# A change to a kernel

A Trainium2 kernel in raw Bass. Each change is traced through the code before it is run; then its result is given, and at the end why.

## The inputs

From the reference program:

~~~python
kernel_name = 'mk_conv_seq_d4_conv_nchw512_r4_0f64cb'
~~~

The reference program's inputs, by name, type and shape:

~~~text
x: float32 [8, 128, 32, 32]
L0_conv_gn_w: float32 [128]
L0_conv_gn_b: float32 [128]
L0_conv_qkv_w: float32 [384, 128]
L0_conv_qkv_b: float32 [384]
L0_conv_proj_w: float32 [128, 128]
L0_conv_proj_b: float32 [128]
L1_conv_gamma: float32 [128]
L1_conv_beta: float32 [128]
L1_conv_w_qkv: float32 [384, 128]
L1_conv_b_qkv: float32 [384]
L1_conv_w_proj: float32 [128, 128]
L1_conv_b_proj: float32 [128]
L2_conv_gn_gamma: float32 [128]
L2_conv_gn_beta: float32 [128]
L2_conv_wq: float32 [128, 128]
L2_conv_bq: float32 [128]
L2_conv_wk: float32 [128, 128]
L2_conv_bk: float32 [128]
L2_conv_wv: float32 [128, 128]
L2_conv_bv: float32 [128]
L2_conv_wp: float32 [128, 128]
L2_conv_bp: float32 [128]
L3_conv_gamma: float32 [128]
L3_conv_beta: float32 [128]
L3_conv_wq: float32 [128, 128]
L3_conv_bq: float32 [128]
L3_conv_wk: float32 [128, 128]
L3_conv_bk: float32 [128]
L3_conv_wv: float32 [128, 128]
L3_conv_bv: float32 [128]
L3_conv_wo: float32 [128, 128]
L3_conv_bo: float32 [128]
~~~

## The kernel

This version passes the check below. Parts that the changes do not touch are left out, as marked.

~~~python
from contextlib import ExitStack
import concourse.bass as bass
from concourse import mybir
ALU = mybir.AluOpType
ACT = mybir.ActivationFunctionType
AX = mybir.AxisListType
F32 = mybir.dt.float32
BF16 = mybir.dt.bfloat16
F32R = mybir.dt.float32r
P = 128
T = 1024
B = 8
HALF = 512
TILES = T // P
GROUP = 4
# ... lines 16 to 24 stand in the diff
NO = P + 1
NW = NG + NO + 1
def set_up_constants(nc, pool, gmat, ident, ready):
    nc.gpsimd.memset(gmat[:, :], 1.0 / GROUP).then_inc(ready, 1)
# ... lines 29 to 39 left out
def combine_weights(nc, to, wg):
    nc.tensor.matmul(to[:, P:2 * P], wg[:, W_V:W_V + P], wg[:, W_P:W_P + P], start=True, stop=True)
    nc.tensor.matmul(to[:, 2 * P:3 * P], wg[:, W_BV:W_BV + 1].to_broadcast([P, P]), wg[:, W_P:W_P + P], start=True, stop=True)
class Own:
    def __init__(self, eng, sem):
        self.eng, self.sem, self.n = eng, sem, 0
    def mark(self, instruction):
        instruction.then_inc(self.sem, 1)
        self.n += 1
    def wait(self):
        self.eng.wait_ge(self.sem, self.n)
    def done(self, instruction):
        self.mark(instruction)
        self.wait()
    def drain(self):
        self.eng.sem_inc(self.sem, -self.n)
        self.n = 0
def many_heads(nc, ctx0, kept, x, w, bv, out):
    EPS = 1e-5
    NEXT_EPS = 1e-6
# ... lines 60 to 65 stand in the diff
    PAIRS = 2 * B // 2
    BANKS = 3
    STEP = 2 * UNITS
    CONSTS = 6
    def bank(n):
        return n % STEP % BANKS if n % STEP < STEP - 1 else 1
    def last_in_bank(n):
        return next(m for m in range(n - 1, n - 5, -1) if bank(m) == bank(n))
    ctx = ExitStack()
    with ctx:
        def sb(name, shape, dt=F32):
            return ctx.enter_context(nc.sbuf_tensor("h_" + name, shape, dt))
        def psum(name, shape):
# ... lines 79 to 94 stand in the diff
        y = sb("y", [P, T])
# ... lines 96 to 103 stand in the diff
        gs = sb("gs", [P, 2])
        co = sb("co", [P, 6])
        s_ps = [psum(f"s_ps{i}", [P, HALF]) for i in range(BANKS)]
        st_ps = [psum(f"st_ps{i}", [P, HALF]) for i in range(BANKS)]
        pv_ps = psum("pv", [P, HALF])
        misc = psum("misc", [P, HALF])
        misc_bf = misc[:, :].bitcast(BF16)
        consts = sem("consts")
        ones = sem("ones")
        kq_full = sem("kq_full")
        max_done = sem("max_done")
        scores_ready = sem("scores_ready")
        st_ready = sem("st_ready")
        exp_done = sem("exp_done")
# ... lines 118 to 133 left out
        mrow_dma = sem("mrow_dma")
# ... lines 135 to 140 left out
        y_ready = sem("y_ready")
        g_in = sem("g_in")
        rep_dma, load_dma, av_dma, den_dma, copy_dma, store_dma = (
            sem(n) for n in ("rep_dma", "load_dma", "av_dma", "den_dma", "copy_dma", "store_dma"))
# ... lines 145 to 154 stand in the diff
                sp.dma_start(x_in[:, :], row).then_inc(load_dma, 16)
                sp.dma_start(wg[:, 0:columns], w[layer, :, 0:columns]).then_inc(load_dma, 16)
# ... lines 157 to 171 stand in the diff
            sp.wait_ge(load_dma, 48)
            sp.sem_inc(load_dma, -48)
# ... lines 174 to 179 stand in the diff
            sp.sem_inc(y_ready, -1)
            load_g(x[1, :, :], 0)
            sp.wait_ge(load_dma, 48)
            sp.sem_inc(load_dma, -48)
            sp.wait_ge(copy_dma, 16 * B)
            sp.sem_inc(g_in, 1)
            def last_output(row):
                kept["gather"](sp, 1, av_dma)
                sp.dma_start(x_res[:, :], row).then_inc(load_dma, 16)
                sp.wait_ge(av_dma, 16 * 2 * (QUAD + 1))
                sp.sem_inc(av_dma, -16 * 2 * (QUAD + 1))
                sp.sem_inc(av_free, 1)
                sp.dma_start(den[:, :], den_dram.rearrange("h (p t) -> (h p) t", p=CH)).then_inc(den_dma, 16)
# ... lines 193 to 195 left out
            def spread():
                sp.dma_start(rden_dram.rearrange("h (p t) -> (h p) t", p=CH), rden[:, :]).then_inc(den_dma, 16)
                sp.wait_ge(den_dma, 16)
                sp.dma_start(rrep[:, :], rden_dram.rearrange("h (a t) -> h a t", a=1).to_broadcast([HEADS, CH, T])).then_inc(den_dma, 16)
# ... lines 200 to 204 left out
            def body(pair, first=False, last=False):
                for u in range(2):
                    i = 2 * pair + u
                    if first and u == 0:
# ... lines 209 to 218 left out
                    if not (first and u == 0):
# ... lines 220 to 238 left out
            body(0, first=True)
            with sp.Fori(1, PAIRS - 1) as pair:
                body(pair)
            body(PAIRS - 1, last=True)
            sp.wait_ge(av_dma, 16 * (QUAD + 1))
        @block.gpsimd
        def _(pool):
            own = Own(pool, pool_own)
# ... lines 247 to 252 stand in the diff
                own.done(tt(co[:, 4:5], co[:, 1:2], exponent[:, :], ALU.pow))
                own.done(tt(co[:, 2:3], co[:, 4:5], wg[:, W_GAMMA:W_GAMMA + 1], ALU.mult))
                own.done(tt(co[:, 5:6], gs[:, 0:1], co[:, 2:3], ALU.mult))
                own.done(tt(co[:, 3:4], wg[:, W_BETA:W_BETA + 1], co[:, 5:6], ALU.subtract))
                pool.sem_inc(scale_ready, 1)
            def split(n, which):
                pool.wait_ge(evacuated, n)
                split_parts(nc.gpsimd, own, which)
                pool.sem_inc(parts_ready, 1)
            def normalise(n):
                pool.wait_ge(o_in, n)
# ... lines 264 to 278 stand in the diff
            split_max(1, 0)
            pool.sem_inc(nmax_ready, -1)
            own.drain()
            def body(first=False, last=False):
                for u in range(2):
# ... lines 284 to 288 left out
                    if first and u == 0:
# ... lines 290 to 302 left out
            body(first=True)
# ... lines 304 to 307 left out
        def _(dve):
            own = Own(dve, dve_own)
            def statistics(part):
                if part < 2:
                    own.mark(nc.vector.bn_stats(bst[:, part, :], x_in[:, part * HALF:(part + 1) * HALF]))
                elif part == 2:
                    own.wait()
                    own.mark(nc.vector.bn_aggr(mv[:, :], bst[:, :, :]))
                else:
                    own.wait()
                    own.mark(nc.vector.tensor_copy(st2[:, 0:1], mv[:, 0:1]))
                    nc.vector.scalar_tensor_tensor(out=st2[:, 1:2], in0=mv[:, 0:1], scalar=mv[:, 0:1], in1=mv[:, 1:2],
                                                   op0=ALU.mult, op1=ALU.add).then_inc(stats_ready, 1)
            def coefficients(n, eps=EPS, of_next=False):
                dve.wait_ge(misc_for_dve, n)
                own.done(nc.vector.tensor_copy(gs[:, :], misc[:, 0:2]))
                if of_next:
                    own.done(nc.vector.tensor_copy(kept["value_weights"][:, :], misc[:, P:3 * P]))
                dve.sem_inc(misc_dve, 1)
                own.done(nc.vector.scalar_tensor_tensor(out=co[:, 0:1], in0=gs[:, 0:1], scalar=gs[:, 0:1],
                                                        in1=gs[:, 1:2], op0=ALU.mult, op1=ALU.subtract))
                nc.vector.tensor_scalar(co[:, 1:2], co[:, 0:1], -1.0, eps, ALU.mult, ALU.add).then_inc(coef_ready, 1)
            def values(n, par, c, of_next=False):
                dve.wait_ge(misc_for_dve, n)
                if of_next:
                    nc.vector.tensor_tensor(
                        full["v"][:, c * HALF:(c + 1) * HALF].rearrange("p (s c) -> p s c", s=4),
# ... lines 335 to 338 left out
                nc.vector.tensor_tensor(
                    vT[par][:, 4 * c:4 * c + 4, :, 0:CH],
                    misc[:, :].rearrange("p (s h c) -> p s h c", s=4, h=HEADS),
                    bvb[:, :].rearrange("p (a h c) -> p a h c", a=1, h=HEADS).to_broadcast([P, 4, HEADS, CH]),
# ... lines 343 to 346 left out
            def output(n, c, nothing=False):
                dve.wait_ge(misc_for_dve, n)
                if not nothing:
                    own.done(nc.vector.scalar_tensor_tensor(
                        out=y[:, c * HALF:(c + 1) * HALF], in0=misc[:, :], scalar=wo[:, P:P + 1],
# ... lines 352 to 368 stand in the diff
            for part in range(4):
                statistics(part)
            coefficients(1)
            for n, which in enumerate(("k", "q")):
                dve.wait_ge(kq_full, n + 1)
                split_parts(nc.vector, own, which)
# ... lines 375 to 377 left out
            own.done(nc.vector.tensor_tensor(
                vT[0][:, 4:8, :, 0:CH], misc[:, :].rearrange("p (s h c) -> p s h c", s=4, h=HEADS),
                bvb[:, :].rearrange("p (a h c) -> p a h c", a=1, h=HEADS).to_broadcast([P, 4, HEADS, CH]), ALU.add))
# ... lines 381 to 388 stand in the diff
                statistics(part)
            own.wait()
            dve.sem_inc(g_in, -2)
            own.drain()
            def body(first=False, last=False):
                for s in range(4):
                    u = s // 2
                    no_output = first and u == 0
                    for k in range(GROUPS):
                        if s % 2 == 0:
# ... lines 399 to 406 left out
                            if k == V0 + 1:
                                values(base + 2, 1 - u, 0, last and u == 1)
                            if k == V1 + 1:
# ... lines 410 to 422 stand in the diff
                    dve.sem_inc(scores_ready, 4 * LEAD)
                if not last:
                    dve.sem_inc(g_in, -2)
                dve.sem_inc(misc_for_dve, -10)
                dve.sem_inc(den_ready, -2)
                dve.sem_inc(scores_ready, -4 * STEP)
                own.drain()
            body(first=True)
# ... lines 431 to 434 left out
        def _(act):
            own = Own(act, act_own)
            def evacuate(n, which, c, hold=False):
                act.wait_ge(misc_for_act, n)
                bias = wg[:, W_BQ:W_BQ + 1] if which == "q" else wg[:, W_BK:W_BK + 1]
                cols = slice(c * HALF, (c + 1) * HALF)
                own.mark(nc.scalar.activation(full[which][:, cols], misc[:, :], ACT.Identity, bias=bias))
            def leading(which, c):
                cols = slice(c * HALF, (c + 1) * HALF)
                own.mark(nc.scalar.copy(parts[which][:, 0, cols], full[which][:, cols]))
            def normalise(c):
                cols = slice(c * HALF, (c + 1) * HALF)
                nc.scalar.activation(h[:, cols], x_in[:, cols], ACT.Identity, bias=co[:, 3:4],
# ... lines 448 to 460 stand in the diff
            act.wait_ge(scale_ready, 1)
            act.sem_inc(scale_ready, -1)
            normalise(0)
            normalise(1)
            for n, (which, c) in enumerate((("k", 0), ("k", 1), ("q", 0), ("q", 1))):
                evacuate(n + 1, which, c)
                own.wait()
                act.sem_inc(misc_act, 1)
                leading(which, c)
                own.wait()
# ... lines 471 to 476 left out
            def body(first=False, last=False):
                for s in range(4):
                    u, quad = s // 2, s % 2
                    base = 8 * u + 6 * quad
                    order = [MAX1, MAX0] if quad else [K0, K1, MAX1, Q0, Q1, MAX0]
                    if last and s == 3:
                        order = [MAX1]
                    for k in range(GROUPS):
                        g = GROUPS * s + k
                        act.wait_ge(pv_done, g + 1)
                        sums_due = k % TILES == 1 and not (first and g == 1)
                        if sums_due:
                            if k > TILES and quad == 0:
                                if first and u == 0:
                                    act.sem_inc(av_free, 1)
                                act.wait_ge(av_free, u + 1)
                            sums(g - 1, quad if k > TILES else 1 - quad, 0 if k > TILES else 1)
                        for j in range(QUAD):
                            n = QUAD * g + j
                            act.wait_ge(st_ready, n + 1)
                            nc.scalar.activation(probs[g % 2][:, j, :], st_ps[bank(n)][:, :], ACT.Exp,
                                                 scale=1.0 / CH ** 0.5).then_inc(exp_done, 1)
                            if j == 0 and sums_due:
                                own.wait()
                                act.sem_inc(pv_free, 1)
                                if k < TILES:
                                    act.sem_inc(av_ready, 1)
                            if j == 0 and k - 1 in order:
# ... lines 505 to 508 left out
                                else:
                                    own.wait()
                                    act.sem_inc(misc_act, 1)
                            if quad == 0 and not (last and u == 1):
                                if j == 1 and k - 1 in (K0, K1, Q0, Q1):
                                    leading("k" if k - 1 in (K0, K1) else "q", int(k - 1 in (K1, Q1)))
                                if j == 3 and k - 1 in (K1, Q1):
                                    own.wait()
                                    act.sem_inc(evacuated, 1)
                            if j % 2 == 1 and k == K0 - 1 and quad == 0:
# ... lines 519 to 531 left out
                act.sem_inc(pv_done, -4 * GROUPS)
                act.sem_inc(st_ready, -4 * GROUPS * QUAD)
# ... lines 534 to 537 left out
            body(first=True)
# ... lines 539 to 542 left out
            own.done(nc.scalar.copy(av[1][:, HALF:T], pv_ps[:, :]))
        @block.tensor
        def _(pe):
            def project(c, column, ready):
                nc.tensor.matmul(misc[:, :], wg[:, column:column + P], h[:, c * HALF:(c + 1) * HALF],
                                 start=True, stop=True).then_inc(ready, 1)
            def project_values(c, of_next=False):
                weights = kept["value_weights"][:, 0:P] if of_next else wg[:, W_V:W_V + P]
# ... lines 551 to 554 left out
                product.then_inc(misc_for_dve, 1)
            def project_output(c):
                nc.tensor.matmul(misc[:, :], wo[:, 0:P], attn[:, c * HALF:(c + 1) * HALF],
                                 start=True, stop=True).then_inc(misc_for_dve, 1)
# ... lines 559 to 565 stand in the diff
                for j in range(QUAD):
                    product = nc.tensor.matmul(pv_ps[32 * j:32 * j + 32, :], vT[par][:, k % TILES, quad * QUAD + j, :],
# ... lines 568 to 577 stand in the diff
            pe.sem_inc(pv_free, 1)
            pe.wait_ge(consts, 3)
            pe.wait_ge(stats_ready, 1)
            average()
# ... lines 582 to 590 left out
            pe.wait_ge(misc_act, 4)
            project_values(0)
            pe.wait_ge(misc_dve, 2)
# ... lines 594 to 609 stand in the diff
            pe.sem_inc(h_ready, -2)
            pe.sem_inc(misc_act, -4)
            pe.sem_inc(rep_ready, -1)
            pe.wait_ge(max_done, 4 * LEAD - 4)
            pe.sem_inc(max_done, -(4 * LEAD - 4))
            pe.sem_inc(nparts_ready, -1)
            def body(first=False, last=False):
                for s in range(4):
                    u, quad = s // 2, s % 2
                    par = u
                    a, d = 8 * u, 5 * u
                    def products(k):
                        g = GROUPS * s + k
                        pe.wait_ge(exp_done, QUAD * (g + 2))
                        if k % TILES == 0:
                            pe.wait_ge(pv_free, 2 * s + k // TILES + 1)
                        group_products((s if k >= 0 else s - 1) % 4, k % GROUPS).then_inc(pv_done, 1)
                    def in_shared_bank(k):
                        if k == MAX1:
                            if quad == 0:
# ... lines 630 to 636 left out
                        elif k == MAX0:
                            if quad == 0:
# ... lines 639 to 643 left out
                        elif quad == 1:
# ... lines 645 to 670 left out
                        elif k == O0:
                            pe.wait_ge(misc_act, a + 7)
                            if first and u == 0:
# ... lines 674 to 677 left out
                                project_output(0)
                        elif k == O1:
                            pe.wait_ge(misc_dve, d + 4)
                            if first and u == 0:
# ... lines 682 to 716 stand in the diff
                pe.sem_inc(pv_free, -8)
                pe.sem_inc(stats_ready, -2)
                pe.sem_inc(misc_act, -16)
# ... lines 720 to 723 left out
            body(first=True)
# ... lines 725 to 727 left out
            pe.wait_ge(exp_done, QUAD * (4 * GROUPS + 1))
            group_products(3, GROUPS - 1).then_inc(pv_done, 1)
def one_head(nc, ctx0, kept, w, bv, out):
    EPS = 1e-6
    SCALE = float(P) ** -0.5
    HT = TILES // 2
    PAIRS = 2 * B // 2
    BODY = 2 * TILES
    STATS = 3
# ... lines 737 to 741 left out
    def shared_bank(first, last):
        places, number, before = [], {}, {}
        taken = {"act": 0, "dve": 0}
        previous = ("dve", 1)
        for u in range(2):
            chosen = FIRST_PLACES if first and u == 0 else {} if last and u == 1 else PLACES
# ... lines 748 to 756 left out
    with ctx:
        def sb(name, shape, dt=F32):
            return ctx.enter_context(nc.sbuf_tensor("o_" + name, shape, dt))
# ... lines 760 to 763 left out
        q = [sb(f"q{i}", [P, 2, T], F32R) for i in range(2)]
        k = [sb(f"k{i}", [P, 2, T], F32R) for i in range(2)]
        vT = [sb(f"vT{i}", [P, 2, TILES, P], F32R) for i in range(2)]
        full, x_res, wo, attn = kept["full"], kept["x_res"], kept["wo"], kept["attn"]
        probs = [sb(f"probs{i}", [P, T]) for i in range(2)]
        pT = [sb(f"pT{i}", [P, 2, TILES, HALF], F32R) for i in range(2)]
        x_in = sb("x_in", [P, T])
        wg = [sb(f"wg{i}", [P, NW]) for i in range(2)]
        value_weights = kept["value_weights"]
        h = sb("h", [P, T])
        y = sb("y", [P, T])
# ... lines 775 to 781 left out
        nmax = sb("nmax", [P, 2])
# ... lines 783 to 785 left out
        s_ps = [psum(f"s{i}", [P, 2, HALF]) for i in range(2)]
        t_ps = [psum(f"t{i}", [P, HT, P]) for i in range(2)]
        pv_ps = psum("pv", [P, HALF])
        misc = psum("misc", [P, HALF])
# ... lines 790 to 829 left out
        def _(sp):
            def load_weights(par, layer):
                sp.dma_start(wg[par][:, :], w[layer, :, :]).then_inc(w_dma[par], 16)
# ... lines 833 to 836 left out
            sp.wait_ge(rows_dma, 16 * (QUAD + 1))
            sp.dma_start(kept["den"][:, :], kept["den_dram"].rearrange("h (p t) -> (h p) t", p=CH)).then_inc(rows_dma, 16)
            sp.wait_ge(rows_dma, 16 * (QUAD + 2))
            sp.sem_inc(den_ready, 1)
            sp.wait_ge(rden_ready, 1)
            sp.dma_start(kept["rden_dram"].rearrange("h (p t) -> (h p) t", p=CH), kept["rden"][:, :]).then_inc(rows_dma, 16)
            sp.wait_ge(rows_dma, 16 * (QUAD + 3))
            sp.dma_start(kept["rrep"][:, :], kept["rden_dram"].rearrange("h (a t) -> h a t", a=1).to_broadcast([HEADS, CH, T])).then_inc(rows_dma, 16)
            sp.wait_ge(rows_dma, 16 * (QUAD + 4))
            sp.sem_inc(rrep_ready, 1)
            sp.sem_inc(w_used, 1)
            def body(pair, last=False):
                for u in range(2):
                    i = 2 * pair + u
# ... lines 851 to 863 left out
            with sp.Fori(0, PAIRS - 1) as pair:
                body(pair)
            body(PAIRS - 1, last=True)
            for c in range(2):
                sp.wait_ge(y_ready, c + 1)
                cols = slice(c * HALF, (c + 1) * HALF)
# ... lines 870 to 872 left out
        def _(pool):
            own = Own(pool, pool_own)
            nc.gpsimd.tensor_scalar(ident[:, :], kept["ident"][:, :], 1.0, None, ALU.mult).then_inc(consts, 1)
            def coefficients(n, par):
                pool.wait_ge(coef_ready, n)
                tt = nc.gpsimd.tensor_tensor
                own.done(tt(co[:, 4:5], co[:, 1:2], exponent[:, :], ALU.pow))
                own.done(tt(co[:, 2:3], co[:, 4:5], wg[par][:, W_GAMMA:W_GAMMA + 1], ALU.mult))
                own.done(tt(co[:, 5:6], gs[:, 0:1], co[:, 2:3], ALU.mult))
                tt(co[:, 3:4], wg[par][:, W_BETA:W_BETA + 1], co[:, 5:6], ALU.subtract).then_inc(scale_ready, 1)
            def split(source, hi, lo, ready):
                own.done(nc.gpsimd.tensor_copy(hi, source))
                nc.gpsimd.tensor_tensor(lo, source, hi.bitcast(F32), ALU.subtract).then_inc(ready, 1)
# ... lines 886 to 923 left out
        def _(dve):
            own = Own(dve, dve_own)
            def statistics(part):
# ... lines 927 to 929 left out
                own.wait()
                if part == 2:
                    own.mark(nc.vector.bn_aggr(mv[:, :], bst[:, :, :]))
                else:
                    own.done(nc.vector.tensor_copy(st2[:, 0:1], mv[:, 0:1]))
                    nc.vector.scalar_tensor_tensor(out=st2[:, 1:2], in0=mv[:, 0:1], scalar=mv[:, 0:1], in1=mv[:, 1:2],
                                                   op0=ALU.mult, op1=ALU.add).then_inc(stats_ready, 1)
            def coefficients(n):
# ... lines 938 to 941 left out
                nc.vector.tensor_scalar(co[:, 1:2], co[:, 0:1], -1.0, EPS, ALU.mult, ALU.add).then_inc(coef_ready, 1)
# ... lines 943 to 966 left out
            def maximum(n, tile):
                dve.wait_ge(s_ready, n)
                b = tile % 2
                own.done(nc.vector.tensor_reduce(nmax[:, b:b + 1], s_ps[b][:, :, :], AX.XY, ALU.max, negate=True))
                nc.vector.tensor_scalar(bias[:, b:b + 1], nmax[:, b:b + 1], SCALE, None, ALU.mult).then_inc(bias_ready, 1)
# ... lines 972 to 975 left out
            def rests(m):
                for bank in range(2):
                    dve.wait_ge(hi_ready, 2 * m + bank + 1)
                    to = (slice(None), slice(bank * HT, (bank + 1) * HT), slice(m % HT * P, (m % HT + 1) * P))
                    pt = pT[m // HT % 2]
                    nc.vector.tensor_tensor(pt[:, LO, :, :][to], t_ps[bank][:, :, :],
                                            pt[:, HI, :, :][to].bitcast(F32), ALU.subtract).then_inc(t_free, 1)
            def split_rest(n, operand, name):
                dve.wait_ge(hi_of_first, n)
                nc.vector.tensor_tensor(operand[:, LO, :], full[name][:, :], operand[:, HI, :].bitcast(F32),
                                        ALU.subtract).then_inc(kq_parts, 2)
# ... lines 987 to 1049 left out
        def _(act):
# ... lines 1051 to 1055 left out
            def normalised():
                normalise(0)
                normalise(1)
                own.wait()
                act.sem_inc(h_ready, 1)
                act.sem_inc(x_used, 1)
            def evacuate(n, name, c, par):
                act.wait_ge(misc_for_act, n)
                column = W_BK if name == "k" else W_BQ
# ... lines 1065 to 1077 left out
            def products(n, c):
                act.wait_ge(pv_ready, n)
                own.done(nc.scalar.copy(attn[:, c * HALF:(c + 1) * HALF], pv_ps[:, :]))
                act.sem_inc(pv_free, 1)
                act.sem_inc(half_ready, 1)
            for operand, name in ((k[0], "k"), (q[0], "q")):
                nc.scalar.copy(operand[:, HI, :], full[name][:, :]).then_inc(hi_of_first, 1)
# ... lines 1085 to 1090 left out
            def body(first=False, last=False):
                _, number, _, taken = shared_bank(first, last)
                for m in range(BODY):
                    u, tile = m // TILES, m % TILES
                    if tile % HT == 0 and not (first and u == 0):
                        products(m // HT + 1, 0 if tile < HT else 1)
# ... lines 1097 to 1101 left out
                    for bank in range(2):
                        act.wait_ge(t_ready, 2 * m + bank + 1)
                        nc.scalar.copy(pT[m // HT % 2][:, HI, bank * HT:(bank + 1) * HT, m % HT * P:(m % HT + 1) * P],
                                       t_ps[bank][:, :, :]).then_inc(hi_ready, 1)
# ... lines 1106 to 1118 left out
            body(first=True)
# ... lines 1120 to 1122 left out
            products(1, 0)
            products(2, 1)
        @block.tensor
        def _(pe):
            def project(par, c, column):
                nc.tensor.matmul(misc[:, :], wg[par][:, column:column + P], h[:, c * HALF:(c + 1) * HALF],
# ... lines 1129 to 1135 left out
            def project_output(c):
                nc.tensor.matmul(misc[:, :], wo[:, 0:P], attn[:, c * HALF:(c + 1) * HALF],
# ... lines 1138 to 1140 left out
            def split_product(to, stationary, moving, start=True, stop=True):
                pairs = ((HI, HI), (HI, LO), (LO, HI))
                for n, (a, b) in enumerate(pairs):
                    last = nc.tensor.matmul(to, stationary(a), moving(b), start=start and n == 0,
                                            stop=stop and n == len(pairs) - 1)
                return last
            def scores(par, n):
                tile = n % TILES
                for c in range(2):
                    last = split_product(s_ps[n % 2][:, c, :],
                                         lambda part: q[par][:, part, tile * P:(tile + 1) * P],
                                         lambda part: k[par][:, part, c * HALF:(c + 1) * HALF])
                last.then_inc(s_ready, 1)
            def products(half, quarter):
                for st in (2 * quarter, 2 * quarter + 1):
                    last = split_product(pv_ps[:, :], lambda part: vT[half // 2 % 2][:, part, st, :],
                                         lambda part: pT[half % 2][:, part, st, :],
                                         start=(st == 0), stop=(st == TILES - 1))
                if quarter == 3:
                    last.then_inc(pv_ready, 1)
# ... lines 1161 to 1168 left out
            def body(first=False, last=False):
                places, _, before, taken = shared_bank(first, last)
                for m in range(BODY):
                    u, tile = m // TILES, m % TILES
                    def in_shared_bank(place):
                        name = places[u].get((tile, place))
                        if name is None:
                            return
                        reader, count = before[u, name]
                        pe.wait_ge(misc_act if reader == "act" else misc_dve, count)
                        if name == "avg":
                            pe.wait_ge(stats_ready, u + 1)
                            pe.wait_ge(w_dma[1 - u], 16)
                            combine_weights(nc, misc, wg[1 - u])
                            average()
                        elif name == "o0":
                            pe.wait_ge(attn_ready, 1)
                            project_output(0)
                        elif name == "o1":
                            project_output(1)
                        elif name[0] == "v":
                            project_values(int(name[1]))
                        else:
                            if name == "k0":
                                pe.wait_ge(h_ready, u + 1)
                            project(1 - u, int(name[1]), W_K if name[0] == "k" else W_Q)
# ... lines 1195 to 1197 left out
                    if tile == TILES - 2 and not (last and u == 1):
                        pe.wait_ge(kq_parts, 4 * u + 4)
                    if not (last and m >= BODY - 2):
                        scores((m + 2) // TILES % 2, m + 2)
                    in_shared_bank(0)
                    for bank in range(2):
                        pe.wait_ge(t_free, 2 * m + bank + 1)
                        for n in range(HT):
                            st = bank * HT + n
                            transposed = nc.tensor.transpose(t_ps[bank][:, n, :], probs[m % 2][:, st * P:(st + 1) * P], ident[:, :])
                        transposed.then_inc(t_ready, 1)
                    in_shared_bank(1)
                    if m >= HT or not first:
# ... lines 1211 to 1214 left out
                        products((m // HT + 3) % 4, m % HT)
                    in_shared_bank(2)
# ... lines 1217 to 1228 left out
            body(first=True)
# ... lines 1230 to 1234 left out
            for quarter in range(4):
                products(3, quarter)
def layout(inputs):
    import numpy as np
    def column(a):
        return np.asarray(a).reshape(P, 1)
    stack, rows = [], []
    for gamma, beta, qkv_w, qkv_b, proj_w, proj_b in (
        ("L0_conv_gn_w", "L0_conv_gn_b", "L0_conv_qkv_w", "L0_conv_qkv_b", "L0_conv_proj_w", "L0_conv_proj_b"),
        ("L1_conv_gamma", "L1_conv_beta", "L1_conv_w_qkv", "L1_conv_b_qkv", "L1_conv_w_proj", "L1_conv_b_proj"),
# ... lines 1245 to 1253 stand in the diff
        rows.append(bqkv[:, 2].reshape(1, P))
    for names in (
        ("L2_conv_wq", "L2_conv_wk", "L2_conv_wv", "L2_conv_gn_gamma", "L2_conv_gn_beta", "L2_conv_bq", "L2_conv_bk",
# ... lines 1257 to 1259 left out
    ):
        a = [np.asarray(inputs[n]) for n in names]
        a[2] = a[2].T
        stack.append(np.concatenate([m.T if m.ndim == 2 else column(m) for m in a], axis=1))
        rows.append(a[-1].reshape(1, P))
    return np.stack(stack), np.stack(rows)
def keep(nc, ctx):
    def sb(name, shape, dt=F32):
        return ctx.enter_context(nc.sbuf_tensor(name, shape, dt))
    kept = {
        "full": {name: sb(f"full_{name}", [P, T]) for name in ("q", "k", "v")},
        "av": [sb(f"av{i}", [P, T]) for i in range(2)],
        "num": sb("num", [P, T]),
        "den": sb("den", [P, HEADS * T // P]),
        "rden": sb("rden", [P, HEADS * T // P]),
        "rrep": sb("rrep", [P, T]),
        "attn": sb("attn", [P, T]),
        "x_res": sb("x_res", [P, T]),
# ... lines 1278 to 1282 left out
        "den_dram": nc.dram_tensor("den_dram", (HEADS, T), F32).ap(),
        "rden_dram": nc.dram_tensor("rden_dram", (HEADS, T), F32).ap(),
    }
    def gather(sp, quad, done):
        rows = kept["av"][quad]
        sp.dma_start(kept["den_dram"][quad * QUAD:(quad + 1) * QUAD, :], rows[CH:P:32, :]).then_inc(done, 16)
        for j in range(QUAD):
            to = (quad * QUAD + j) * CH
            sp.dma_start(kept["num"][to:to + CH, :], rows[32 * j:32 * j + CH, :]).then_inc(done, 16)
# ... lines 1292 to 1298 left out
def kernel(**inputs):
# ... lines 1300 to 1302 left out
    x = np.ascontiguousarray(np.asarray(inputs["x"]).reshape(B, P, T))
# ... lines 1304 to 1307 left out
    out = nc.dram_tensor("out_dram", (B, P, T), F32, kind="ExternalOutput").ap()
    program(nc, *args, out)
    result = run_bass_kernel_spmd(nc, [arrays], core_ids=[0])
    return result.results[0]["out_dram"].reshape(np.asarray(inputs["x"]).shape)
~~~

## The check

Each version is built for the chip and then run in the instruction-level simulator with its race detector on. The run must end, and the outputs must be finite and agree with the reference within bounds. A version can fail by a data race, a semaphore race, a deadlock, NaN or inf, wrong values, a read of memory that it has not written, or a refusal by the build. The simulator fills memory that was never written with NaN and refuses most reads of bytes that still belong to an earlier tile.

## Change 1, to the kernel above

~~~diff
--- before.py
+++ after.py
@@ -16,9 +16,11 @@
 HEADS = 8
 CH = P // HEADS
 QUAD = 4
-TERMS = 6
+TERMS = 3
+ROWS = P // 2
 KS = TERMS * CH
-KM = KS + 3
+MAX_PARTS = 3
+KM = KS + MAX_PARTS
 W_Q, W_K, W_V, W_GAMMA, W_BETA, W_BQ, W_BK = 0, P, 2 * P, 3 * P, 3 * P + 1, 3 * P + 2, 3 * P + 3
 NG = 3 * P + 4
 W_P, W_BP, W_BV = NG, NG + P, NG + P + 1
@@ -60,6 +62,7 @@
     GROUPS = 2 * TILES
     UNITS = QUAD * TILES
     MH = UNITS // 2
+    MP = MH // 2
     LEAD = 12
     AVG, K0, K1, MAX1, Q0, Q1, V0, V1, MAX0, O0, O1 = 0, 3, 4, 5, 6, 7, 8, 11, 13, 14, 15
     STATS = 8
@@ -79,16 +82,15 @@
             return ctx.enter_context(nc.psum_tensor("h_" + name, shape, F32))
         def sem(name):
             return ctx0.enter_context(nc.semaphore("h_" + name))
-        qrep = [sb(f"qrep{i}", [P, 2, HEADS, HALF], BF16) for i in range(2)]
-        krep = [sb(f"krep{i}", [P, HEADS, T], BF16) for i in range(2)]
+        qrep = [sb(f"qrep{i}", [P, 2, HEADS // 2, HALF], F32R) for i in range(2)]
+        krep = [sb(f"krep{i}", [P, HEADS // 2, T], F32R) for i in range(2)]
         vT = [sb(f"vT{i}", [P, TILES, HEADS, 32]) for i in range(2)]
         probs = [sb(f"probs{i}", [P, QUAD, HALF]) for i in range(2)]
         x_in = sb("x_in", [P, T])
         wg = sb("wg", [P, NW])
         bvb = sb("bvb", [P, P])
         h = sb("h", [P, T])
-        parts = {"q": sb("qp", [P, 3, T], BF16), "k": sb("kp", [P, 3, T], BF16)}
-        rest = sb("rest", [P, T])
+        parts = {"q": sb("qp", [P, 2, T], F32R), "k": sb("kp", [P, 2, T], F32R)}
         full, av, num, den, rden, rrep, attn, x_res, wo, gmat, ident, exponent, den_dram, rden_dram = (
             kept[name] for name in ("full", "av", "num", "den", "rden", "rrep", "attn", "x_res", "wo", "gmat", "ident",
                                     "exponent", "den_dram", "rden_dram"))
@@ -96,8 +98,8 @@
         half_nmax = sb("half_nmax", [P, 2, UNITS])
         nmax = sb("nmax", [P, UNITS])
         nrest = sb("nrest", [P, MH])
-        nparts = [sb(f"nparts{i}", [P, 3, MH], BF16) for i in range(2)]
-        mrow = [sb(f"mrow{i}", [3 * MH, P], BF16) for i in range(2)]
+        nparts = [sb(f"nparts{i}", [P, 2, MAX_PARTS, MP], BF16) for i in range(2)]
+        mrow = [sb(f"mrow{i}", [MAX_PARTS * MH, P], F32R) for i in range(2)]
         bst = sb("bst", [P, 2, 6])
         mv = sb("mv", [P, 2])
         st2 = sb("st2", [P, 2])
@@ -145,10 +147,8 @@
         act_own, dve_own, pool_own = sem("act_own"), sem("dve_own"), sem("pool_own")
         block = ctx.enter_context(nc.Block())
         def split_parts(engine, own, which):
-            tt, whole, (lead, middle, last) = engine.tensor_tensor, full[which][:, :], (parts[which][:, p, :] for p in range(3))
-            own.mark(tt(middle, whole, lead, ALU.subtract))
-            own.done(tt(rest[:, :], whole, lead, ALU.subtract))
-            own.done(tt(last, rest[:, :], middle, ALU.subtract))
+            own.done(engine.tensor_tensor(parts[which][:, 1, :], full[which][:, :], parts[which][:, 0, :].bitcast(F32),
+                                          ALU.subtract))
         @block.sync
         def _(sp):
             def load_g(row, layer, columns=NG):
@@ -157,15 +157,20 @@
                 sp.dma_start(bvb[:, :], bv[layer, :, :].to_broadcast([P, P])).then_inc(load_dma, 16)
             def replicate(par, u):
                 sp.wait_ge(parts_ready, 2 * u + 1)
-                for term, part in enumerate((0, 1, 2, 0, 1, 0)):
-                    sp.dma_start(krep[par][term * CH:(term + 1) * CH, :, :], parts["k"][:, part, :]).then_inc(rep_dma, 16)
+                for term, part in enumerate((0, 0, 1)):
+                    for r in range(2):
+                        to, of = r * ROWS + term * CH, slice(r * ROWS, (r + 1) * ROWS)
+                        sp.dma_start(krep[par][to:to + CH, :, :].bitcast(F32),
+                                     parts["k"][of, part, :].bitcast(F32)).then_inc(rep_dma, 16)
                 sp.wait_ge(parts_ready, 2 * u + 2)
-                for term, part in enumerate((0, 0, 0, 1, 1, 2)):
-                    for th in range(2):
-                        sp.dma_start(qrep[par][term * CH:(term + 1) * CH, th, :, :],
-                                     parts["q"][:, part, th * HALF:(th + 1) * HALF]).then_inc(rep_dma, 16)
-                sp.wait_ge(rep_dma, 16 * 3 * TERMS)
-                sp.sem_inc(rep_dma, -16 * 3 * TERMS)
+                for term, part in enumerate((0, 1, 0)):
+                    for r in range(2):
+                        to, of = r * ROWS + term * CH, slice(r * ROWS, (r + 1) * ROWS)
+                        for th in range(2):
+                            sp.dma_start(qrep[par][to:to + CH, th, :, :].bitcast(F32),
+                                         parts["q"][of, part, th * HALF:(th + 1) * HALF].bitcast(F32)).then_inc(rep_dma, 16)
+                sp.wait_ge(rep_dma, 16 * 6 * TERMS)
+                sp.sem_inc(rep_dma, -16 * 6 * TERMS)
                 sp.sem_inc(rep_ready, 1)
                 sp.sem_inc(parts_free, 1)
             load_g(x[0, :, :], 0)
@@ -174,6 +179,7 @@
             sp.sem_inc(g_in, 1)
             for b in range(B):
                 sp.dma_start(out[b, :, :], x[b, :, :]).then_inc(copy_dma, 16)
+            sp.wait_ge(ones, 1)
             replicate(0, 0)
             sp.sem_inc(parts_ready, -2)
             sp.wait_ge(y_ready, 1)
@@ -247,6 +253,10 @@
             set_up_constants(nc, pool, gmat, ident, consts)
             nc.gpsimd.memset(exponent[:, :], -0.5).then_inc(consts, 1)
             pool.wait_ge(consts, CONSTS)
+            for par in range(2):
+                for r in range(2):
+                    own.done(nc.gpsimd.memset(krep[par][r * ROWS + 32:(r + 1) * ROWS, :, :].bitcast(F32), 1.0))
+            pool.sem_inc(ones, 1)
             def coefficients(u):
                 pool.wait_ge(coef_ready, u + 1)
                 tt = nc.gpsimd.tensor_tensor
@@ -264,15 +274,16 @@
                 nc.gpsimd.tensor_tensor(attn[:, :], num[:, :], rrep[:, :], ALU.mult).then_inc(attn_ready, 1)
             def split_max(n, th):
                 pool.wait_ge(nmax_ready, n)
-                new, to = nmax[:, th * MH:(th + 1) * MH], nparts[th]
-                own.done(nc.gpsimd.tensor_scalar(to[:, 0, :], new, 1.0, None, ALU.mult))
-                own.done(nc.gpsimd.tensor_tensor(nrest[:, :], new, to[:, 0, :], ALU.subtract))
-                own.done(nc.gpsimd.tensor_scalar(to[:, 1, :], nrest[:, :], 1.0, None, ALU.mult))
-                own.done(nc.gpsimd.tensor_tensor(to[:, 2, :], nrest[:, :], to[:, 1, :], ALU.subtract))
+                new = nmax[:, th * MH:(th + 1) * MH].rearrange("p (r m) -> p r m", r=2)
+                left = nrest[:, :].rearrange("p (r m) -> p r m", r=2)
+                to = nparts[th]
+                own.done(nc.gpsimd.tensor_scalar(to[:, :, 0, :], new, 1.0, None, ALU.mult))
+                own.done(nc.gpsimd.tensor_tensor(left, new, to[:, :, 0, :], ALU.subtract))
+                own.done(nc.gpsimd.tensor_scalar(to[:, :, 1, :], left, 1.0, None, ALU.mult))
+                own.done(nc.gpsimd.tensor_tensor(to[:, :, 2, :], left, to[:, :, 1, :], ALU.subtract))
                 pool.sem_inc(nparts_ready, 1)
             coefficients(0)
             for par in range(2):
-                own.done(nc.gpsimd.memset(krep[par][KS:KM, :, :], 1.0))
                 own.done(nc.gpsimd.memset(vT[par][:, :, :, CH:32], 1.0))
             pool.sem_inc(ones, 1)
             pool.sem_inc(coef_ready, -1)
@@ -352,17 +363,19 @@
                         in1=x_res[:, c * HALF:(c + 1) * HALF], op0=ALU.add, op1=ALU.add))
                 dve.sem_inc(misc_dve, 1)
                 dve.sem_inc(y_ready, 1)
-            def maximum(n, unit, offset=0):
-                for c in range(2):
-                    dve.wait_ge(scores_ready, 2 * (n + offset) + c + 1)
-                    reduce = nc.vector.tensor_reduce(half_nmax[:, c, unit:unit + 1], s_ps[bank(2 * n + c)][:, :],
+            def maximum(n, pair, c, offset=0):
+                th = pair // MP
+                for r in range(2):
+                    column = th * MH + r * MP + pair % MP
+                    dve.wait_ge(scores_ready, n + r + offset + 1)
+                    reduce = nc.vector.tensor_reduce(half_nmax[:, c, column:column + 1], s_ps[bank(n + r)][:, :],
                                                      AX.X, ALU.max, negate=True)
-                    if unit % MH != MH - 1 or c == 0:
+                    if pair % MP != MP - 1 or c == 0 or r == 0:
                         reduce.then_inc(max_done, 1)
                     else:
                         own.done(reduce)
                         dve.sem_inc(max_done, 1)
-                        half = slice(unit + 1 - MH, unit + 1)
+                        half = slice(th * MH, (th + 1) * MH)
                         nc.vector.tensor_tensor(nmax[:, half], half_nmax[:, 0, half], half_nmax[:, 1, half],
                                                 ALU.min).then_inc(nmax_ready, 1)
             dve.wait_ge(g_in, 1)
@@ -381,8 +394,9 @@
             dve.sem_inc(misc_dve, 1)
             dve.sem_inc(y_ready, 1)
             dve.sem_inc(misc_for_dve, -3)
-            for unit in range(2 * LEAD):
-                maximum(unit - 2 * LEAD, unit, 2 * LEAD)
+            for pair in range(LEAD):
+                for c in range(2):
+                    maximum(4 * (pair - LEAD) + 2 * c, pair, c, 4 * LEAD)
             dve.sem_inc(scores_ready, -4 * LEAD)
             dve.wait_ge(g_in, 2)
             for part in range(4):
@@ -410,13 +424,13 @@
                                 values(base + 3, 1 - u, 1, last and u == 1)
                             if k == O0 + 1:
                                 output(base + 4, 0, no_output)
-                        for unit in (2 * k, 2 * k + 1):
-                            if s % 2 == 1 and unit % 2 == 1 and STATS <= k < STATS + 4 and not (last and s == 3):
+                        for c in range(2):
+                            if s % 2 == 1 and c == 1 and STATS <= k < STATS + 4 and not (last and s == 3):
                                 if k == STATS:
                                     dve.wait_ge(g_in, u + 1)
                                 statistics(k - STATS)
-                            if not (last and s == 3 and unit + 2 * LEAD >= UNITS):
-                                maximum(UNITS * s + unit, (unit + 2 * LEAD) % UNITS)
+                            if not (last and s == 3 and k + LEAD >= GROUPS):
+                                maximum(STEP * s + 4 * k + 2 * c, (k + LEAD) % GROUPS, c)
                     if s % 2 == 0:
                         output(5 * u + 5, 1, no_output)
                 if last:
@@ -448,13 +462,14 @@
                                      scale=co[:, 2:3]).then_inc(h_ready, 1)
             def max_rows(n, th):
                 act.wait_ge(misc_for_act, n)
-                own.mark(nc.scalar.copy(mrow[th][:, :], misc_bf[0:3 * MH, 0:P]))
+                own.mark(nc.scalar.copy(mrow[th][:, :], misc_bf[0:MAX_PARTS * MH, 0:P]))
             def send_max_rows(step, th):
                 own.wait()
                 act.sem_inc(misc_act, 1)
                 par, quad = step // 2 % 2, step % 2
-                act.dma_start(qrep[par][KS:KM, th, quad * QUAD:(quad + 1) * QUAD, :],
-                              mrow[th][:, :]).then_inc(mrow_dma, 16)
+                for r in range(2):
+                    act.dma_start(qrep[par][r * ROWS + KS:r * ROWS + KM, th, quad * 2:(quad + 1) * 2, :].bitcast(F32),
+                                  mrow[th][r * MAX_PARTS * MP:(r + 1) * MAX_PARTS * MP, :].bitcast(F32)).then_inc(mrow_dma, 16)
             def sums(n, quad, th):
                 act.wait_ge(pv_done, n + 2)
                 own.mark(nc.scalar.copy(av[quad][:, th * HALF:(th + 1) * HALF], pv_ps[:, :]))
@@ -559,7 +574,7 @@
             def average():
                 nc.tensor.matmul(misc[:, 0:2], gmat[:, :], st2[:, :], start=True, stop=True).then_inc(misc_for_dve, 1)
             def transpose_max(th):
-                nc.tensor.transpose(misc_bf[0:3 * MH, 0:P], nparts[th][:, :, :].rearrange("p a b -> p (a b)"),
+                nc.tensor.transpose(misc_bf[0:MAX_PARTS * MH, 0:P], nparts[th][:, :, :, :].rearrange("p r a b -> p (r a b)"),
                                     ident[:, :]).then_inc(misc_for_act, 1)
             def group_products(step, k):
                 par, quad = step // 2, step % 2
@@ -568,10 +583,11 @@
                                                probs[k % 2][:, j, :], start=(k % TILES == 0),
                                                stop=(k % TILES == TILES - 1))
                 return product
-            def row_scores(n, par, quad, unit, c):
-                th, head, tile = unit // MH, quad * QUAD + unit % MH // (TILES // 2), unit % (TILES // 2)
-                nc.tensor.matmul(s_ps[bank(n)][:, :], qrep[par][0:KS, th, head, tile * P:(tile + 1) * P],
-                                 krep[par][0:KS, head, c * HALF:(c + 1) * HALF],
+            def row_scores(n, par, quad, pair, c, r):
+                th, m, tile = pair // MP, quad * 2 + pair % MP // (TILES // 2), pair % (TILES // 2)
+                rows = slice(r * ROWS, r * ROWS + KS)
+                nc.tensor.matmul(s_ps[bank(n)][:, :], qrep[par][rows, th, m, tile * P:(tile + 1) * P],
+                                 krep[par][rows, m, c * HALF:(c + 1) * HALF],
                                  start=True, stop=True).then_inc(scores_ready, 1)
             pe.sem_inc(pv_done, 2)
             pe.sem_inc(exp_done, QUAD)
@@ -594,16 +610,17 @@
             project_values(1)
             pe.wait_ge(misc_dve, 3)
             pe.wait_ge(rep_ready, 1)
-            for unit in range(2 * LEAD):
+            for pair in range(LEAD):
                 for c in range(2):
-                    n = 2 * unit + c - 4 * LEAD
-                    if last_in_bank(n) >= -4 * LEAD:
-                        pe.wait_ge(max_done, last_in_bank(n) + 1 + 4 * LEAD)
-                    row_scores(n, 0, 0, unit, c)
-                if unit == MH + 3:
+                    for r in range(2):
+                        n = 4 * (pair - LEAD) + 2 * c + r
+                        if last_in_bank(n) >= -4 * LEAD:
+                            pe.wait_ge(max_done, last_in_bank(n) + 1 + 4 * LEAD)
+                        row_scores(n, 0, 0, pair, c, r)
+                if pair == MP + 1:
                     pe.wait_ge(nparts_ready, 1)
                     transpose_max(0)
-            pe.wait_ge(ones, 1)
+            pe.wait_ge(ones, 2)
             pe.wait_ge(consts, CONSTS)
             pe.sem_inc(stats_ready, -1)
             pe.sem_inc(misc_dve, -3)
@@ -682,35 +699,39 @@
                                 pe.sem_inc(misc_for_dve, 1)
                             else:
                                 project_output(1)
-                    def m_unit(unit, half):
-                        of_next, m = divmod(unit + 2 * LEAD, UNITS)
+                    def scores_ahead(k, c):
+                        of_next, pair = divmod(k + LEAD, GROUPS)
                         ms = s + of_next
                         if last and ms == 4:
                             return
-                        n = STEP * s + 2 * unit + half
-                        pe.wait_ge(max_done, last_in_bank(n) + 1 + 4)
-                        if m == 0 and half == 0 and ms % 2 == 0:
+                        if pair == 0 and c == 0 and ms % 2 == 0:
                             pe.wait_ge(rep_ready, u + 1)
-                        row_scores(n, ms // 2 % 2, ms % 2, m, half)
+                        for r in range(2):
+                            n = STEP * s + 4 * k + 2 * c + r
+                            pe.wait_ge(max_done, last_in_bank(n) + 1 + 4)
+                            row_scores(n, ms // 2 % 2, ms % 2, pair, c, r)
+                    def column_scores(k, m):
+                        th, st = k // TILES, k % TILES
+                        for r in range(2):
+                            n = QUAD * (GROUPS * s + k) + 2 * m + r
+                            rows = slice(r * ROWS, r * ROWS + KM)
+                            pe.wait_ge(exp_done, last_in_bank(n) + 1 + QUAD)
+                            nc.tensor.matmul(st_ps[bank(n)][:, :], krep[par][rows, quad * 2 + m, st * P:(st + 1) * P],
+                                             qrep[par][rows, th, quad * 2 + m, :],
+                                             start=True, stop=True).then_inc(st_ready, 1)
                     for k in range(GROUPS):
-                        th, st = k // TILES, k % TILES
-                        if st == 0:
-                            pe.wait_ge(mrow_dma, 16 * (2 * s + th + 1))
-                        for j in range(QUAD):
-                            n = QUAD * (GROUPS * s + k) + j
-                            head = quad * QUAD + j
-                            pe.wait_ge(exp_done, last_in_bank(n) + 1 + QUAD)
-                            nc.tensor.matmul(st_ps[bank(n)][:, :], krep[par][0:KM, head, st * P:(st + 1) * P],
-                                             qrep[par][0:KM, th, head, :],
-                                             start=True, stop=True).then_inc(st_ready, 1)
-                            if j == 2 and not (first and n < QUAD):
-                                products(k - 1)
-                            m_unit(2 * k + j // 2, j % 2)
-                            if j == 3:
-                                in_shared_bank(k)
+                        if k % TILES == 0:
+                            pe.wait_ge(mrow_dma, 32 * (2 * s + k // TILES + 1))
+                        column_scores(k, 0)
+                        scores_ahead(k, 0)
+                        column_scores(k, 1)
+                        if not (first and s == 0 and k == 0):
+                            products(k - 1)
+                        scores_ahead(k, 1)
+                        in_shared_bank(k)
                 if last:
                     return
-                pe.sem_inc(mrow_dma, -16 * 8)
+                pe.sem_inc(mrow_dma, -32 * 8)
                 pe.sem_inc(rep_ready, -2)
                 pe.sem_inc(exp_done, -4 * GROUPS * QUAD)
                 pe.sem_inc(max_done, -4 * STEP)
@@ -1245,9 +1266,9 @@
     ):
         wqkv = np.asarray(inputs[qkv_w]).reshape(HEADS, 3, CH, P)
         bqkv = np.asarray(inputs[qkv_b]).reshape(HEADS, 3, CH)
-        wq, wk = (wqkv[:, n].transpose(2, 1, 0).reshape(P, P) for n in (0, 1))
+        wq, wk = (wqkv[:, n].reshape(HEADS // 2, 2, CH, P).transpose(3, 1, 2, 0).reshape(P, P) for n in (0, 1))
         wv = wqkv[:, 2].transpose(2, 0, 1).reshape(P, P)
-        bq, bk = (bqkv[:, n].transpose(1, 0).reshape(P, 1) for n in (0, 1))
+        bq, bk = (bqkv[:, n].reshape(HEADS // 2, 2, CH).transpose(1, 2, 0).reshape(P, 1) for n in (0, 1))
         stack.append(np.concatenate([wq, wk, wv, column(inputs[gamma]), column(inputs[beta]), bq, bk,
                                      np.asarray(inputs[proj_w]).T, column(inputs[proj_b]),
                                      bqkv[:, 2].reshape(P, 1)], axis=1))
~~~

### Trace

1. Hunks in order.
 - Constants: `TERMS = 3`, `ROWS = 64`, `KS = 48`, `KM = 51`, `MP = 8`.
 - Buffers: `qrep`, `krep` and `parts` become F32R, `rest` goes, and `nparts` and `mrow` change shape.
 - `split_parts`: one subtract.
 - `replicate`: 18 DMAs on `rep_dma`, with a new SP wait on `ones`.
 - Pool: memsets of `krep`, an added increment of `ones`, and `split_max` on strided views.
 - DVE: `maximum` numbered by pair, c and r, and its callers.
 - ACT: `max_rows`, and `send_max_rows` with two DMAs.
 - PE: `transpose_max`, `row_scores`, the lead loop, `ones` 2, `column_scores`, `scores_ahead`, the order of `products`, and `mrow_dma` in 32s.
 - `layout`: column order of wq, wk, bq and bk.

2. Space. `qrep` was 2·8·512·2 = 16384 bytes each and is now 2·4·512·4 = 16384. `krep` is 16384 both ways. `parts` goes from 2·6144 to 2·8192, and `rest` gives back 4096, so they balance. `nparts` is 96 bytes both ways, and `mrow` grows from 256 to 512 each. Net growth is 512 bytes per partition; the whole total cannot be formed.

3. Head layout. `reshape(HEADS // 2, 2, CH, P).transpose(3, 1, 2, 0)` puts head 2m+r, channel ch in column r·64 + ch·4 + m, and the biases use the same order. The DMA for r takes `parts["k"][of, part, :]`, 64 rows ordered (ch m), into `krep` rows `to:to + CH` of [16, 4, 1024]. Element order agrees: row ch, slot m. Does the value side agree? `column_scores` uses slot quad·2+m and n offset 2m+r, so j = 2m+r and head = quad·4+j, which is what `vT[par][:, k % TILES, quad * QUAD + j, :]` takes. The mapping holds.

4. Terms. k parts (0,0,1) meet q parts (0,1,0): hi·hi, hi·lo, lo·hi, the same three as `split_product` in `one_head`. `parts[...][:, 0]` is written by ACT's `leading` in F32R, and part 1 is the residual against that rounded value. DMA count: 3·2 for k and 3·2·2 for q make 18; the wait is 16·6·3 = 16·18. Exact.

5. Row coverage. Pool sets rows 32..63 and 96..127 of `krep` to 1.0. Term 2 then overwrites 32..47 and 96..111, leaving 48..50 and 112..114 as ones. Could a memset land after the DMA? Both `par` buffers are finished with `own.done` before the first `pool.sem_inc(ones, 1)`, and SP has `sp.wait_ge(ones, 1)` before `replicate(0, 0)`. PE sees `rep_ready` after that. The second increment comes after the `vT` memsets, and PE waits for 2. Both increments are from Pool in order, so neither value is ambiguous. `qrep` rows 48..50 are read only over KM rows, after `mrow_dma`; rows 51..63 are never read.

6. Operands. Every tensor operand starts at partition 0 or 64 with 48 or 51 rows, and the memsets start at 32 or 96 with 32 rows. The Trainium skill's TensorE page has the row tile follow the SBUF start partition at 0/32/64/96, so both starts are allowed. The DMAs bitcast both sides to F32, which avoids the float32r cast that the DMA page reserves for GpSimd. Whether the builder objects to an F32R operand whose bytes came by an F32 DMA or memset the Trainium skill does not say; no printed line refuses it.

7. Max rows. `column = th * MH + r * MP + pair % MP`; for pair 7, c=1, r=1 this is 15, the final column of half 0, and for pair 15 it is 31. The condition skips `then_inc` exactly there, and `sem_inc` supplies the same count. `nparts` flattened as (r a b) gives 2·3·8 = 48 rows, transposed to `misc_bf[0:48, 0:P]`, and copied to `mrow` [48, 128]. Per r, 24 rows = 3 parts × (2 slots × 4 tiles) fill `qrep` rows 48..50 of [3, 2, 512]. `row_scores` uses slot pair%8//4 and tile pair%4, so the order agrees. Three bf16 parts are exact in F32R.

8. Two increments on `mrow_dma`. Can a later send fill an earlier wait? The wait at k=0, s=0 is 32, needing both DMAs of the first send. MAX1's transpose comes at the end of k=5, behind that wait; MAX0's at k=13, behind the k=8 wait. Thus only one send is outstanding per wait. Eight waits per body consume `-32 * 8`.

9. Score counters. Lead: n runs -48..-1; DVE waits n+r+49, so 1..48, matching 48 matmuls. PE keeps `max_done` at n_done+4 after subtracting 44, as `scores_ahead` expects. Body: n = 64s+4k+2c+r, maximum 255; DVE uses the same n. In the last body, k ≥ 4 at s=3 is skipped by both, and `4 * LEAD` = 48 makes up the missing counts.

10. Banks. PE runs r=0 and r=1 in different row tiles, and the PSUM page warns that different row tiles may not write one bank together. n=0,1 use banks 0,1; n=62,63,64,65 use 2,1,0,1. Bank 1 recurs at 65 after 63, but `last_in_bank(65)` = 63 and PE waits for its reader. `last_in_bank(64)` = 60 and `last_in_bank(66)` = 62 lie inside the search range. The wait on the reader separates each reuse.

11. Does moving `products(k - 1)` after all four column scores deadlock? Column score j=3 at n=4g+3 waits for exp 4g. ACT's group g needs `pv_done` g+1; with the seed of 2 this is products through g-2, issued in the previous trip. For k=1, `products(0)` also waits `pv_free`, which ACT gives after exp j=0 of group g, whose score was already issued. At k=15, n=63 waits for exp 61, j=1 of the same group; scores j=0 and j=1 are already out and ACT needs only products(13). No cycle.

12. DVE against PE. At n=4k+3, `scores_ahead` waits for maximum 4k, so DVE must have entered trip k. Its `values` or `output` there wait for products from `in_shared_bank(k-1)`, issued at the end of the previous trip. The chain advances. In the lead, `transpose_max(0)` at pair 9 needs `nmax_ready` from pair 7, already fed.

13. Weighing. Counts, layouts and orders agree everywhere checked. The riskiest new access is the overlap of the `krep` ones memset with the term-2 DMA, closed by `sp.wait_ge(ones, 1)`. The residual doubt is a builder rule on F32R operands filled through F32 bitcasts. The forecast is a pass.

Verdict before the run: it passes the check (chance of passing: 81 in 100).

### Result

The version passed the check. It also gave the right result on a Trainium2 chip.

## Why change 1 passed

A near version failed with a data race:

~~~text
RaceCondition: Serialization hazard (Pool instruction with Q7 core 2 writing SBUF partitions 32-47 then Pool instruction with Q7 core 0 writing SBUF partitions 32-47): the earlier instruction is Pool instruction #11 and engine Pool is only synchronized with Pool instructions through #9 when the current instruction issues; two Q7 cores both reading, or both writing, the same 16 SBUF partitions at the same time can corrupt data and hang the Pool engine (seen on trn2 hardware). Make the Pool engine wait for the earlier instruction's completion before it issues the current one.
Earlier instruction:
[cut]
~~~

From that version to this one:

~~~diff
--- before.py
+++ after.py
@@ -253,10 +253,9 @@
             set_up_constants(nc, pool, gmat, ident, consts)
             nc.gpsimd.memset(exponent[:, :], -0.5).then_inc(consts, 1)
+            pool.wait_ge(consts, CONSTS)
             for par in range(2):
                 for r in range(2):
-                    own.mark(nc.gpsimd.memset(krep[par][r * ROWS + 32:(r + 1) * ROWS, :, :].bitcast(F32), 1.0))
-            own.wait()
+                    own.done(nc.gpsimd.memset(krep[par][r * ROWS + 32:(r + 1) * ROWS, :, :].bitcast(F32), 1.0))
             pool.sem_inc(ones, 1)
-            pool.wait_ge(consts, CONSTS)
             def coefficients(u):
                 pool.wait_ge(coef_ready, u + 1)
~~~

The easiest place to break is Pool's start. In a Pool compute instruction the Q7 cores are counted from the operand's start partition. In a start-0 memset of 128 partitions, core 2 writes 32 to 47. In the `krep` memset that starts at `r * ROWS + 32` = 32, core 0 writes them.

The near version's message names exactly that: core 2 and then core 0 writing 32-47, with Pool synchronized only through #9 while the earlier instruction is #11. The earlier one is likely `nc.gpsimd.memset(exponent[:, :], -0.5)`; the message as printed gives no buffer name. There, `pool.wait_ge(consts, CONSTS)` stood after the new memsets. Here it stands before them, so Pool waits for the constants' completion first.

The message states the rule by partitions and not by tensors: two cores both reading, or both writing, the same 16 partitions must be separated by a completion wait. The Trainium skill's GPSIMD page agrees that consecutive Pool instructions are no barrier between cores.

Changing `own.mark` to `own.done` also waits between the four memsets. Equal starts use equal cores, and 32 to 63 and 96 to 127 are disjoint, so that part looks unnecessary for this message; it alone was not run. Before the change, the `krep[par][KS:KM, :, :]` memset at partition 96 came after the constants' wait and `coefficients(0)`.

The trace in hindsight. The pass was forecast, but no step tested Pool's cores on shared partitions. Step 5 came nearest: it ordered the memsets against the DMAs and PE, and step 13 ranked that overlap riskiest.

Step 6 is false in "Every tensor operand starts at partition 0 or 64 with 48 or 51 rows": the changed `transpose_max` reads `nparts[th]` over 128 partitions.

Step 1 is false in saying that `mrow` changes shape: `MAX_PARTS` is 3, so it stays [48, 128], and only its type changes, from BF16 to F32R.

The other recounted sums hold: 18 DMAs, 48 lead scores, maximum 255.

Steps 8 and 12 lean on left-out lines of `in_shared_bank`. Step 7's "exact in F32R" is unsupported; the pass shows only agreement within bounds. The result settles step 6's doubt: the build accepts the F32R operands filled through F32 bitcasts.

To carry over. When a change adds a Pool compute instruction starting at a nonzero partition, work out which Q7 core serves each 16 partitions, counted from that start. Then check for a completion wait or an explicit drain after any earlier Pool instruction that reached those partitions with another core, both reading or both writing, whatever the tensor.
